# A change to a kernel

A Trainium2 kernel in raw Bass. Each change is traced through the code before it is run; then its result is given, and at the end why.

## The inputs

From the reference program:

~~~python
kernel_name = 'mk_perceiver_d2_seqx_r8_040a48'
~~~

The reference program's inputs, by name, type and shape:

~~~text
x: float32 [16, 64, 128]
ctx_1024: float32 [16, 1601, 128]
L0_xattn_wq: float32 [128, 128]
L0_xattn_bq: float32 [128]
L0_xattn_wk: float32 [128, 128]
L0_xattn_bk: float32 [128]
L0_xattn_wv: float32 [128, 128]
L0_xattn_bv: float32 [128]
L0_xattn_wo: float32 [128, 128]
L0_xattn_bo: float32 [128]
L0_attn_W_KQV: float32 [384, 128]
L0_attn_W_O: float32 [128, 128]
L0_ffn_router_w: float32 [8, 128]
L0_ffn_w1: float32 [128, 1024]
L0_ffn_w2: float32 [1024, 128]
L1_xattn_ln1_w: float32 [128]
L1_xattn_ln1_b: float32 [128]
L1_xattn_ln2_w: float32 [128]
L1_xattn_ln2_b: float32 [128]
L1_xattn_Wq: float32 [128, 1024]
L1_xattn_Wkv: float32 [128, 2048]
L1_xattn_Wo: float32 [1024, 128]
L1_attn_time_decay: float32 [16, 1]
L1_attn_time_first: float32 [16, 1]
L1_attn_time_mix: float32 [1, 1, 128]
L1_attn_Wk: float32 [128, 128]
L1_attn_Wv: float32 [128, 128]
L1_attn_Wr: float32 [128, 128]
L1_attn_Wo: float32 [128, 128]
L1_ffn_w1: float32 [128, 512]
L1_ffn_b1: float32 [512]
L1_ffn_w2: float32 [512, 128]
L1_ffn_b2: float32 [128]
~~~

## The kernel

This version passes the check below. Parts that the changes do not touch are left out, as marked.

~~~python
import math
from contextlib import ExitStack
import concourse.bass as bass
from concourse import mybir
ALU = mybir.AluOpType
ACT = mybir.ActivationFunctionType
AX_X = mybir.AxisListType.X
F32 = mybir.dt.float32
F32R = mybir.dt.float32r
U32 = mybir.dt.uint32
P = 128
D = 128
BATCH, SEQ, CTX = 16, 64, 1601
TOKENS = BATCH * SEQ
TOK_TILES = TOKENS // P
HEADS = 16
PAIRS = HEADS // 2
QUAD = 4
QUADS = PAIRS // QUAD
FULL = CTX // P
TAIL = CTX - FULL * P
BANK = 512
# ... lines 23 to 43 left out
    def sem(name):
        made.append(nc.alloc_semaphore(tag + name, num=FIRST_SEMAPHORE + len(made)))
        return made[-1]
# ... lines 47 to 71 left out
def attend(nc, g, lay, ctx):
    tag = lay.tag
    def sb(name, shape, dt=F32):
        return ctx.enter_context(nc.sbuf_tensor(tag + name, shape, dt))
    sem = semaphores_of_part(nc, ctx, tag)
# ... lines 77 to 107 left out
    own.sb, own.sem, own.score_ps, own.turn_ps = sb, sem, score_ps, turn_ps
# ... lines 109 to 130 left out
    def _(pool):
        def make_diag(q, taken):
# ... lines 133 to 138 left out
            nc.gpsimd.tensor_tensor(diag[:], ident.unsqueeze(1).broadcast_to([P, QUAD, P]),
                                    rden[:].unsqueeze(2).broadcast_to([P, QUAD, P]), ALU.mult).then_inc(diag_done, 1)
# ... lines 141 to 156 left out
    def _(pe):
# ... lines 158 to 185 left out
        def body(k, kind):
            for s in range(SLOTS):
# ... lines 188 to 193 left out
                for c in range(CHUNKS):
                    if before and c % 2 == 0:
                        pe.wait_ge(exp_done, (pair - 1) * 2 + c // 2 + 1)
                    place, cols = slice(places[c], places[c] + widths[c]), slice(starts[c], starts[c] + widths[c])
                    passes = lay.score_passes(m, u, j)
                    for i, (queries, keys_t) in enumerate(passes):
                        mm = nc.tensor.matmul(score_ps[:, place], queries, keys_t[:, cols], start=(i == 0), stop=(i == len(passes) - 1))
# ... lines 201 to 232 left out
    def _(act):
# ... lines 234 to 256 left out
        def body(k, kind):
            for s in range(SLOTS):
# ... lines 259 to 268 left out
                for c, cols in enumerate(exps_of):
                    nc.scalar.activation(prob[s % 2][:, probs_of[c]], score_ps[:, cols], ACT.Exp, bias=neg_max[:, s % 2:s % 2 + 1],
# ... lines 271 to 364 left out
ONES_AT = 96
STACK_ROWS = ONES_AT + QUAD
# ... lines 367 to 384 left out
    octet, at = divmod(STEPS * n + s + 3, STEPS)
    return [("max", octet + 1, i) for i in range(2 * at, min(2 * at + 2, UNITS))] if octet + 1 < OCTETS else []
def small_product_at(n, s):
    if s == 2 and n > 0:
        return ("den", n - 1)
    if s == 4 and n + 1 < OCTETS:
        return ("shift", n + 1)
    return None
def first_sides():
    return [("max", 0, i) for i in range(UNITS)] + [("shift", 0)]
def number_sides():
    sides = first_sides()
    for n in range(OCTETS):
        for s in range(STEPS):
            sides += max_units_at(n, s) + ([small_product_at(n, s)] if small_product_at(n, s) else [])
    sides.append(("den", OCTETS - 1))
    return {side: i for i, side in enumerate(sides)}
def cross_attention_0(nc, g, dram):
    SCALE = E0 ** -0.5
    GROUPS = 2 * QUADS
    LATE_AT = OCTETS // 2
    tiles = [(P if t < FULL else TAIL, P * t) for t in range(TILES_A)]
    step_tiles = [tiles[2 * s:2 * s + 2] for s in range(STEPS)]
    widths = [min(BANK, CTX - BANK * c) for c in range(CHUNKS)]
    number, side_number = number_jobs_0(), number_sides()
    with ExitStack() as ctx:
        def sb(name, shape, dt=F32):
            return ctx.enter_context(nc.sbuf_tensor("a_" + name, shape, dt))
        sem = semaphores_of_part(nc, ctx, "a_")
        xn = g.fold_raw[:, 0:TOK_TILES, :]
        xn_t = g.fold_raw[:, TOK_TILES:2 * TOK_TILES, :].rearrange("p n k -> p (n k)")
        stats, mean_var = sb("stats", [P, TOK_TILES, 6]), sb("mean_var", [P, TOK_TILES, 2])
        rstd, half = sb("rstd", [P, TOK_TILES]), sb("half", [P, TOK_TILES])
        wq3 = sb("wq3", [P, GROUPS, 3, 32])
        wk, bk, wv = sb("wk", [P, D]), sb("bk", [P, 1]), sb("wv", [P, D])
# ... lines 420 to 428 stand in the diff
        k_hi, k_lo = sb("k_hi", [P, CTX], F32R), sb("k_lo", [P, CTX], F32R)
        ctx_hi, ctx_lo = (sb(n, [P, SPLIT_CHUNKS * BANK], F32R) for n in ("ctx_hi", "ctx_lo"))
        wk_hi, wk_lo = sb("wk_hi", [P, D], F32R), sb("wk_lo", [P, D], F32R)
        stack = sb("stack", [STACK_ROWS, 2, GROUPS, CTX + 1], F32R)
        val = [sb(f"val{m}", [P, TILES_A, PAIRS, V_COLS]) for m in range(2)]
        prob = [sb(f"prob{i}", [P, 2, BANK]) for i in range(3)]
        chunk_max, neg_max = sb("chunk_max", [P, QUAD, CHUNKS]), sb("neg_max", [P, QUAD])
        raw = [sb(f"raw{i}", [P, P]) for i in range(2)]
        rden = [sb(f"rden{i}", [P, P]) for i in range(2)]
        st_ps = [ctx.enter_context(nc.psum_tensor(f"a_st_ps{i}", [P, 2, BANK], F32)) for i in range(2)]
        side_ps = [ctx.enter_context(nc.psum_tensor(f"a_side_ps{i}", [P, BANK], F32)) for i in range(2)]
# ... lines 440 to 445 stand in the diff
        bqs_done, bias_made, bias_wide, wo_masked = (sem(n) for n in ("bqs_done", "bias_made", "bias_wide", "wo_masked"))
        q_bd_done, k_high, scored, exp_done, pv_done = (sem(n) for n in ("q_bd_done", "k_high", "scored", "exp_done", "pv_done"))
        stacked = [sem(f"stacked{u}") for u in range(QUADS)]
        side_ready, side_taken, neg_done = (sem(n) for n in ("side_ready", "side_taken", "neg_done"))
        pv_taken, heads_done = (sem(n) for n in ("pv_taken", "heads_done"))
        job_ready, job_taken = sem("job_ready"), sem("job_taken")
        k_loaded, q_loaded = sem("k_loaded"), sem("q_loaded")
        first_turned, first_ctx_t, first_made, first_low = ([sem(f"{what}{b}") for b in range(2)] for what in ("first_turned", "first_ctx_t", "first_made", "first_low"))
        first_values, first_taken = sem("first_values"), sem("first_taken")
        wk_high, wk_split, ctx_high, ctx_split = (sem(n) for n in ("wk_high", "wk_split", "ctx_high", "ctx_split"))
        ctx.enter_context(nc.allow_non_contiguous_dma(reason="vectors: one element per partition"))
        block = ctx.enter_context(nc.Block())
        ident = g.consts[:, C_IDENT:C_IDENT + P]
        def wait_ready(engine, job):
            engine.wait_ge(job_ready, number[job] + 1)
        def wait_context_turned(engine, b):
            if b < 2:
                engine.wait_ge(first_turned[b], CHUNKS)
            else:
                wait_ready(engine, ("ctx_t", 3, b))
        def wait_keys_done(engine, b):
            if b < 2:
                engine.wait_ge(first_low[b], CHUNKS)
            else:
                engine.wait_ge(job_taken, number["k", 3, b] + 1)
        def wait_values_done(engine, b):
            if b < 1:
                engine.wait_ge(first_taken, CHUNKS)
            else:
                engine.wait_ge(job_taken, number["v", 3, b] + 1)
        def wait_side_taken(engine, side):
            engine.wait_ge(side_taken, side_number[side] + 1)
        def octet_of(n):
            b, u = divmod(n, QUADS)
# ... lines 480 to 489 left out
        def _(sp):
# ... lines 491 to 495 left out
            def stack_part(b, group, i):
                part = (k_hi, k_lo, k_hi)[i]
                sp.dma_start(stack[32 * i:32 * i + 32, b % 2, group, 0:CTX].bitcast(F32), part[32 * group:32 * group + 32, :].bitcast(F32)).then_inc(stacked[group // 2], 16)
# ... lines 499 to 517 left out
            for i in range(3):
                sp.dma_start(bq3[32 * i:32 * i + 32, :], dram.L0_xattn_bq.rearrange("(v r) -> r v", v=GROUPS)).then_inc(q_loaded, 16)
                sp.dma_start(wq3[:, :, i, :], dram.L0_xattn_wq.rearrange("d (v r) -> d v r", v=GROUPS)).then_inc(q_loaded, 16)
            sp.dma_start(wv[:], dram.L0_xattn_wv).then_inc(weights_loaded, 16)
            for i in range(3):
                sp.dma_start(block_of[32 * i:32 * i + 32, :], dram.consts[0:32, C_QUADROWS:C_QUADROWS + QUAD]).then_inc(weights_loaded, 16)
            sp.dma_start(g.rest_0[4][:], dram.L0_xattn_bo.partition_broadcast(P)).then_inc(weights_loaded, 16)
            sp.wait_ge(zeroed, 5)
            for j in range(QUAD):
                sp.dma_start(bv_rows[32 * j:32 * j + 16, :],
                             dram.L0_xattn_bv.rearrange("(u j r) -> j r u", u=QUADS, j=QUAD)[j]).then_inc(weights_loaded, 16)
                sp.dma_start(wo_rows[32 * j:32 * j + 16, :, :],
                             dram.L0_xattn_wo.rearrange("(u j r) n -> j r u n", u=QUADS, j=QUAD)[j]).then_inc(weights_loaded, 16)
            for b in range(BATCH):
                if b + 1 < BATCH:
                    wait_context_turned(sp, b)
                    load_ctx(b + 1)
                if b == 0:
                    stack_first_keys()
                    continue
                wait_keys_done(sp, b)
                for u in range(QUADS):
                    if b >= 2:
                        sp.wait_ge(scored, STEPS * (2 * (b - 2) + u + 1))
                    stack_keys(b, u)
                if b == 1:
                    load_rest_0(sp, g, dram, rest_loaded)
                if b == 6:
                    sp.wait_ge(q_split, 2 * GROUPS)
                    load_fold_weights(sp, g, dram, rest_loaded)
            sp.wait_ge(rest_loaded, LOADS_0)
        N_WEIGHTS = 16 * (1 + 3 + 1 + 2 * QUAD)
        @block.gpsimd
        def _(pool):
            def block_diagonal(n):
# ... lines 553 to 561 stand in the diff
                nc.gpsimd.tensor_tensor(g.act_t[:, u, :, b * SEQ:b * SEQ + SEQ], raw[n % 2][:].rearrange("p (i q) -> p i q", i=2),
                                        rden[n % 2][:].rearrange("p (i q) -> p i q", i=2), ALU.mult).then_inc(heads_done, 1)
            def split_context(c, b):
                cols = quad_chunk(c, CTX)
                pool.wait_ge(job_taken, number["ctx_t", c, b] + 1)
                if b > 2:
                    pool.wait_ge(job_ready, number["k", c, b - 1] + 1)
                nc.gpsimd.tensor_copy(ctx_hi[:, cols], ctx_t[:, cols]).then_inc(ctx_high, 1)
                pool.wait_ge(ctx_high, SPLIT_CHUNKS * (b - 2) + c + 1)
                nc.gpsimd.tensor_tensor(ctx_lo[:, cols], ctx_t[:, cols], ctx_hi[:, cols].bitcast(F32), ALU.subtract).then_inc(ctx_split, 1)
            nc.gpsimd.memset(half[:], -0.5).then_inc(zeroed, 1)
            nc.gpsimd.memset(bv_rows[:], 0.0).then_inc(zeroed, 1)
            nc.gpsimd.memset(wo_rows[:], 0.0).then_inc(zeroed, 1)
            for m in range(2):
                nc.gpsimd.memset(val[m][:, :, :, 16:V_COLS], 1.0).then_inc(zeroed, 1)
            pool.wait_ge(eps, 1)
            pool.wait_ge(zeroed, 5)
# ... lines 579 to 587 stand in the diff
            nc.gpsimd.tensor_copy(wk_hi[:], wk[:]).then_inc(wk_high, 1)
            pool.wait_ge(wk_high, 1)
            nc.gpsimd.tensor_tensor(wk_lo[:], wk[:], wk_hi[:].bitcast(F32), ALU.subtract).then_inc(wk_split, 1)
            for n in range(OCTETS):
                if n % 2 == 0 and n // 2 + 2 < BATCH:
                    for c in range(SPLIT_CHUNKS):
                        split_context(c, n // 2 + 2)
                if n + 4 == LATE_AT:
                    pool.wait_ge(q_split, 2 * GROUPS)
                if n + 4 < OCTETS:
                    block_diagonal(n + 4)
                heads_out(n)
        @block.tensor
        def _(pe):
            def scores(n, s):
                b, u, m = octet_of(n)
                t = n * STEPS + s
                if t >= 2:
# ... lines 606 to 613 stand in the diff
                                                q_bd[m][:, 2 * u + v].rearrange("p h q -> p (h q)"), start=True, stop=True)
                last.then_inc(scored, 1)
            def side_product(side):
                what, n = side[:2]
                b, u, m = octet_of(n)
                number = side_number[side]
                bank = side_ps[number % 2]
                if number >= 2:
# ... lines 622 to 634 stand in the diff
                    else:
                        for j in range(QUAD):
                            last = of_pair(bank[:, 66 * j:66 * j + 66], j, slice(3 * BANK, CTX + 1))
                elif what == "shift":
                    pe.wait_ge(neg_done, n + 1)
                    last = nc.tensor.transpose(bank[0:QUAD, 0:P], neg_max[:], ident)
                else:
                    pe.wait_ge(pv_taken, n + 1)
                    last = nc.tensor.matmul(bank[:, 0:P], g.consts[:, C_DENROW:C_DENROW + P], raw[n % 2][:], start=True, stop=True)
                last.then_inc(side_ready, 1)
            def weigh_values(t):
                n, s = divmod(t, STEPS)
                b, u, m = octet_of(n)
                pe.wait_ge(exp_done, t + 1)
                if s == 0:
                    wait_values_done(pe, b)
                    if n:
                        pe.wait_ge(pv_taken, n)
                for i, (rows, _) in enumerate(step_tiles[s]):
                    for j in range(QUAD):
                        last = nc.tensor.matmul(pv_ps[32 * j:32 * j + V_COLS, 0:P], val[m][0:rows, 2 * s + i, QUAD * u + j, :],
                                                prob[t % 3][0:rows, i, P * j:P * j + P], start=(2 * s + i == 0), stop=(2 * s + i == FULL))
                last.then_inc(pv_done, 1)
            def scratch_job(job):
                if not job:
                    return
                what, j = job[0], number[job]
                if j:
                    pe.wait_ge(job_taken, j)
                else:
                    pe.wait_ge(wo_masked, 3)
                if what == "ctx_t":
                    c, b = job[1:]
                    if c == 0:
# ... lines 669 to 671 left out
                elif what == "k":
                    c, b = job[1:]
                    cols = quad_chunk(c, CTX)
                    if c < SPLIT_CHUNKS:
                        pe.wait_ge(wk_split, 1)
                        pe.wait_ge(ctx_split, SPLIT_CHUNKS * (b - 2) + c + 1)
                        for i, (weights, keys) in enumerate(((wk_hi, ctx_hi), (wk_hi, ctx_lo), (wk_lo, ctx_hi))):
                            last = nc.tensor.matmul(scratch[:, 0:widths[c]], weights[:], keys[:, cols], start=(i == 0), stop=(i == 2))
                    else:
                        last = nc.tensor.matmul(scratch[:, 0:widths[c]], wk[:], ctx_t[:, cols], start=True, stop=True)
                elif what == "q":
                    last = nc.tensor.matmul(scratch[0:ONES_AT], wq3[:, job[1]].rearrange("p i r -> p (i r)"), xn_t[:, BANK:2 * BANK], start=True, stop=True)
# ... lines 684 to 693 left out
                nc.tensor.matmul(bank[:, 0:widths[c]], wk[:], ctx_t[:, quad_chunk(c, CTX)], start=True, stop=True).then_inc(first_made[b], 1)
            def make_values(c):
                for i, (rows, col) in enumerate(tiles[4 * c:4 * c + 4]):
                    last = nc.tensor.matmul(value_bank(c)[0:rows, P * i:P * i + D], ctx_t[:, col:col + rows], wv[:], start=True, stop=True)
                last.then_inc(first_values, 1)
            def turn_tokens(i):
                pe.wait_ge(xn_done, i + 1)
                nc.tensor.transpose(context_bank(i // 4)[:, P * (i % 4):P * (i % 4) + P], xn[:, i, :], ident).then_inc(xn_turned, 1)
            sides = first_sides()
            pe.wait_ge(loaded, 32)
            pe.wait_ge(ctx_loaded, 32)
            turn_context(0, 0, context_bank(0))
            turn_context(0, 1, context_bank(1))
            pe.wait_ge(k_loaded, 32)
            for c in range(2):
                make_keys(0, c, key_bank(c))
                turn_context(0, 2 + c, context_bank(2 + c))
            make_keys(0, 2, key_bank(2))
            for i in range(4):
                turn_tokens(i)
            make_keys(0, 3, key_bank(3))
            pe.wait_ge(q_loaded, 96)
            pe.wait_ge(xn_t_done, 1)
            for v in range(GROUPS):
                if v >= 2:
                    pe.wait_ge(first_low[0], v - 1)
                nc.tensor.matmul(q_bank(v)[0:ONES_AT], wq3[:, v].rearrange("p i r -> p (i r)"), xn_t[:, 0:BANK], start=True, stop=True).then_inc(q_proj, 1)
            for i in range(4, TOK_TILES):
                turn_tokens(i)
            pe.wait_ge(weights_loaded, N_WEIGHTS)
            for c in range(2):
                pe.wait_ge(first_low[0], c + 3)
                make_values(c)
            make_values(2)
# ... lines 728 to 733 stand in the diff
            pe.wait_ge(ctx_loaded, 64)
            for c in range(CHUNKS):
                pe.wait_ge(first_taken, c + 1)
                turn_context(1, c, value_bank(c))
                side_product(sides[5 + c])
            for c in range(CHUNKS):
                if c >= 2:
                    pe.wait_ge(first_ctx_t[1], c - 1)
                make_keys(1, c, key_bank(c))
                side_product(sides[9 + c])
            pe.wait_ge(bias_wide, 1)
            pe.wait_ge(first_ctx_t[1], 3)
            for u in range(QUADS):
                mm = nc.tensor.matmul(scratch[:, 0:D], bv_wide[:, u], wo_rows[:, u], start=(u == 0), stop=(u == QUADS - 1))
            mm.then_inc(bias_made, 1)
            for side in sides[UNITS:]:
                side_product(side)
            pe.wait_ge(ones_set, 1)
            pe.wait_ge(pv_cleared, 1)
            pe.wait_ge(first_low[1], CHUNKS)
            for n in range(OCTETS):
                for s in range(STEPS):
                    scores(n, s)
                    for side in max_units_at(n, s):
                        side_product(side)
                    if s == 0 and n:
                        weigh_values(n * STEPS - 1)
                    elif s % 2 == 0 and s:
                        weigh_values(n * STEPS + s - 2)
                        weigh_values(n * STEPS + s - 1)
                    if small_product_at(n, s):
                        side_product(small_product_at(n, s))
                    scratch_job(job_at(n, s))
# ... lines 767 to 769 left out
        def _(act):
# ... lines 771 to 781 left out
            def take(job):
# ... lines 783 to 793 left out
                elif what == "q":
                    act.wait_ge(q_split, GROUPS + c - 1)
                    nc.scalar.activation(q_raw[c % 2][:], scratch[0:ONES_AT], ACT.Identity, bias=bqs[:, c:c + 1], scale=SCALE).then_inc(job_taken, 1)
# ... lines 797 to 820 left out
            for v in range(GROUPS):
# ... lines 822 to 824 left out
                nc.scalar.activation(q_raw[v % 2][:], q_bank(v)[0:ONES_AT], ACT.Identity, bias=bqs[:, v:v + 1], scale=SCALE).then_inc(q_done, 1)
# ... lines 826 to 845 left out
        def _(dve):
            def take_side(side):
# ... lines 848 to 850 left out
                bank = side_ps[number % 2]
                dve.wait_ge(side_ready, number + 1)
                if what == "max":
                    i = side[2]
                    if i == 0 and n:
                        dve.wait_ge(neg_done, n)
                    if i < 3 * QUAD:
                        out, rows = chunk_max[:, i // 3, i % 3:i % 3 + 1], bank[:]
                    else:
                        out = chunk_max[:, :, 3]
                        rows = bank[:, 0:66 * QUAD].rearrange("p (j k) -> p j k", j=QUAD)[:, :, 0:TAIL]
                    nc.vector.reduce_max(out, rows, AX_X).then_inc(side_taken, 1)
                    if i == UNITS - 1:
                        dve.wait_ge(side_taken, number + 1)
                        if n:
                            dve.wait_ge(side_ready, side_number["shift", n - 1] + 1)
                        nc.vector.tensor_reduce(neg_max[:], chunk_max[:], AX_X, ALU.max, negate=True).then_inc(neg_done, 1)
                elif what == "shift":
                    if n >= 4:
                        dve.wait_ge(scored, STEPS * (n - 3))
                    one = g.consts[0:QUAD, C_IDENT:C_IDENT + QUAD].unsqueeze(2).broadcast_to([QUAD, QUAD, P])
                    nc.vector.tensor_tensor(q_bd[m][ONES_AT:STACK_ROWS, 2 * u:2 * u + 2].rearrange("p v (j h) q -> p (v j) (h q)", j=2),
                                            bank[0:QUAD, 0:P].unsqueeze(1).broadcast_to([QUAD, QUAD, P]), one, ALU.mult).then_inc(side_taken, 1)
                else:
                    if n >= 2:
                        dve.wait_ge(heads_done, n - 1)
                    nc.vector.reciprocal(rden[n % 2][:], bank[:, 0:P]).then_inc(side_taken, 1)
            def take_keys(job):
                if not job or job[0] != "k":
                    return
                c, b = job[1:]
                cols = quad_chunk(c, CTX)
                dve.wait_ge(k_high, CHUNKS * b + c + 1)
                nc.vector.scalar_tensor_tensor(k_lo[:, cols], scratch[:, 0:widths[c]], bk[:], k_hi[:, cols].bitcast(F32),
# ... lines 885 to 891 stand in the diff
                nc.vector.tensor_tensor(q_st[64:ONES_AT, v, cols], q_raw[i % 2][64:ONES_AT], q_st[64:ONES_AT, v, cols],
                                        ALU.subtract).then_inc(q_split, 1)
            def take_low_keys(b, c, bank):
                cols = quad_chunk(c, CTX)
                dve.wait_ge(k_high, CHUNKS * b + c + 1)
                nc.vector.scalar_tensor_tensor(k_lo[:, cols], bank[:, 0:widths[c]], bk[:], k_hi[:, cols].bitcast(F32),
                                               ALU.add, ALU.subtract).then_inc(first_low[b], 1)
            def normed_tokens(i):
                nc.vector.tensor_scalar(xn[:, i, :], g.x_tok[:, i, :], mean_var[:, i, 0:1], rstd[:, i:i + 1],
                                        ALU.subtract, ALU.mult).then_inc(xn_done, 1)
            def take_turned(c):
                dve.wait_ge(xn_turned, 4 * c + 4)
                nc.vector.tensor_copy(xn_t[:, c * BANK:c * BANK + BANK], context_bank(c)).then_inc(xn_t_done, 1)
            def split_queries(i):
                high_queries(i)
                low_queries(i)
# ... lines 908 to 913 stand in the diff
            dve.wait_ge(stat, TOK_TILES)
            for i in range(TOK_TILES):
                nc.vector.bn_aggr(mean_var[:, i, :], stats[:, i, :]).then_inc(aggr, 1)
            dve.wait_ge(aggr, TOK_TILES)
            nc.vector.tensor_scalar(rstd[:], mean_var[:, :, 1], LN_EPS, None, ALU.add).then_inc(eps, 1)
            dve.wait_ge(rstd_done, 1)
            for i in range(4):
                normed_tokens(i)
            dve.wait_ge(k_loaded, 32)
            take_low_keys(0, 0, key_bank(0))
            take_low_keys(0, 1, key_bank(1))
            take_turned(0)
            take_low_keys(0, 2, key_bank(2))
            take_low_keys(0, 3, key_bank(3))
            dve.wait_ge(q_loaded, 96)
            nc.vector.tensor_scalar(bqs[:], bq3[:], SCALE, None, ALU.mult).then_inc(bqs_done, 1)
            for i in range(4, TOK_TILES):
                normed_tokens(i)
            for i in range(GROUPS):
                dve.wait_ge(q_done, i + 1)
                split_queries(i)
                if i == 1:
                    take_turned(1)
            dve.wait_ge(weights_loaded, N_WEIGHTS)
            nc.vector.tensor_copy(bv_wide[:], bv_rows[:].unsqueeze(2).broadcast_to([P, QUADS, P])).then_inc(bias_wide, 1)
            for side in sides[0:10]:
                take_side(side)
            for c in range(CHUNKS):
                take_low_keys(1, c, key_bank(c))
                if c < 3:
                    take_side(sides[10 + c])
            dve.wait_ge(first_ctx_t[1], CHUNKS)
            nc.vector.memset(pv_ps[:], 0.0).then_inc(pv_cleared, 1)
            take_side(sides[UNITS])
            for i in range(2):
                nc.vector.tensor_scalar(g.wo_half[:, :, i, :], wo_rows[:], g.consts[:, C_HALFROWS + i:C_HALFROWS + i + 1], None,
                                        ALU.mult).then_inc(wo_masked, 1)
# ... lines 951 to 954 left out
            for n in range(OCTETS):
                for s in range(STEPS):
# ... lines 957 to 961 left out
                    if n in (2, 4, 6, 8) and s == 4:
                        dve.wait_ge(job_taken, number["q", n // 2 - 1, 0] + 1)
                        high_queries(GROUPS + n // 2 - 1)
                    if n in (2, 4, 6, 8) and s == 5:
                        low_queries(GROUPS + n // 2 - 1)
# ... lines 967 to 973 left out
    def sb(name, shape, dt=F32):
        return ctx.enter_context(nc.sbuf_tensor(tag + name, shape, dt))
# ... lines 976 to 979 left out
    sem = semaphores_of_part(nc, ctx, tag)
# ... lines 981 to 1016 left out
def load_rest_1(sp, g, dram, loaded):
    raw, mix, decay_in, first_in, w1, b1, w2, b2 = g.rest_1
    for dst, src in ((raw[:, 0, :], dram.L1_attn_Wk), (raw[:, 1, :], dram.L1_attn_Wv),
                     (raw[:, 2, :], dram.L1_attn_Wr), (raw[:, 3, :], dram.L1_attn_Wo),
                     (mix[:], dram.L1_attn_time_mix.rearrange("a b d -> d (a b)")),
                     (decay_in[:], dram.L1_attn_time_decay.broadcast_to([HEADS, E0])),
                     (first_in[:], dram.L1_attn_time_first.broadcast_to([HEADS, E0])),
# ... lines 1024 to 1031 left out
def rest_of_layer_0(nc, g, dram):
# ... lines 1033 to 1035 left out
    with ExitStack() as ctx:
        def sb(name, shape, dt=F32):
            return ctx.enter_context(nc.sbuf_tensor("b_" + name, shape, dt))
        def two(name, shape, dt=F32):
            return [sb(f"{name}{j}", shape, dt) for j in range(2)]
        sem = semaphores_of_part(nc, ctx, "b_")
# ... lines 1042 to 1049 left out
        k_bd, q_bd = sb("k_bd", [P, 2, 4, SEQ]), sb("q_bd", [P, 2, 4, SEQ])
# ... lines 1051 to 1079 left out
        half_set, scale_set, rounded, biased, ones_set = (sem(n) for n in ("half_set", "scale_set", "rounded", "biased", "ones_set"))
        projected, x1_done, xa_done, xa_turned, xa_copied = (sem(n) for n in ("projected", "x1_done", "xa_done", "xa_turned", "xa_copied"))
        qk_done, v_done, rot1_done, rot2_done, v_bd_done = (sem(n) for n in ("qk_done", "v_done", "rot1_done", "rot2_done", "v_bd_done"))
        kq_done, k_bd_done, q_bd_done, scored = (sem(n) for n in ("kq_done", "k_bd_done", "q_bd_done", "scored"))
# ... lines 1084 to 1096 left out
        TURNED = 3 * PAIRS
        GROUPS = TURNED // 4
# ... lines 1099 to 1134 left out
        def _(pool):
# ... lines 1136 to 1138 left out
            def context_factors():
# ... lines 1140 to 1143 left out
                nc.gpsimd.tensor_tensor(first.shift[:], first.shift[:], first.rstd[:], ALU.mult).then_inc(c_shift, 1)
            def centred_context():
                pool.wait_ge(c_shift, 1)
                for i in range(FULL + 1):
                    rows = key_tiles[i][0]
                    nc.gpsimd.tensor_scalar(first.ctx[0:rows, i, :], first.ctx[0:rows, i, :], first.rstd[0:rows, i:i + 1],
                                            first.shift[0:rows, i:i + 1], ALU.mult, ALU.add).then_inc(c_centred, 1)
            def weighted_context(c):
                n, rows, tiles = (4, P, slice(4 * c, 4 * c + 4)) if c < 3 else (1, TAIL, slice(FULL, FULL + 1))
                w, bias = (v[0:rows].unsqueeze(1).broadcast_to([rows, n, D]) for v in (first.weight, first.bias))
                pool.wait_ge(c_loaded, 64)
                pool.wait_ge(c_centred, 4 * c + n)
                nc.gpsimd.tensor_tensor(first.ctx[0:rows, tiles, :], first.ctx[0:rows, tiles, :], w, ALU.mult).then_inc(c_weighted, 1)
# ... lines 1157 to 1162 left out
            def split_first_queries():
                pool.wait_ge(q_copied, 4)
                mine = q_out[0][:, 0].rearrange("p h q -> p (h q)")
                nc.gpsimd.tensor_copy(first.q_hi[:], mine).then_inc(c_q_high, 1)
                pool.wait_ge(c_q_high, 1)
                nc.gpsimd.tensor_tensor(first.q_lo[:], mine, first.q_hi[:].bitcast(F32), ALU.subtract).then_inc(c_q_split, 1)
# ... lines 1169 to 1178 left out
            nc.gpsimd.tensor_scalar(scaled[:], g.consts[:, C_QUADROWS:C_QUADROWS + 4], SCALE, None, ALU.mult).then_inc(scale_set, 1)
# ... lines 1180 to 1183 left out
            for j in range(2):
                nc.gpsimd.tensor_copy(v_bd[j][:].rearrange("p g h n -> p (g h) n")[:, :, 16:18],
                                      g.consts[:, C_PAIRROWS + 7:C_PAIRROWS + 9].unsqueeze(1).broadcast_to([P, 16, 2])).then_inc(ones_set, 1)
            pool.wait_ge(half_set, 1)
            root(0, 0)
            nc.gpsimd.tensor_tensor(g.x_tok[:, 1:TOK_TILES, :], g.x_tok[:, 1:TOK_TILES, :],
                                    bo[:].unsqueeze(1).broadcast_to([P, TOK_TILES - 1, D]), ALU.add).then_inc(biased, 1)
            for t in range(LAST + 1):
                a, b, c, e = tiles_at(t)
                if a is not None:
                    pool.wait_ge(rot1_done, a + 1)
                    pool.wait_ge(rot2_done, a + 1)
                    if a:
                        pool.wait_ge(k_bd_done, a)
                        pool.wait_ge(q_bd_done, a)
# ... lines 1199 to 1202 left out
                    nc.gpsimd.tensor_tensor(q_bd[:], kq[:, 2:4, :].unsqueeze(2).broadcast_to([P, 2, 4, SEQ]),
                                            g.consts[:, C_GROUPROWS:C_GROUPROWS + 4].unsqueeze(1).unsqueeze(3).broadcast_to([P, 2, 4, SEQ]),
                                            ALU.mult).then_inc(q_bd_done, 1)
# ... lines 1206 to 1209 left out
                if c is not None:
                    pool.wait_ge(xc_done, c + 1)
                    nc.gpsimd.tensor_tensor(lat_w[:], xc[:], ln2_w[:], ALU.mult).then_inc(latw_done, 1)
# ... lines 1213 to 1235 left out
        def _(pe):
# ... lines 1237 to 1263 left out
            def fold(i):
                if i < 2:
                    for k in range(2):
                        pe.wait_ge(f_copied[k], GROUPS // 2)
# ... lines 1268 to 1279 left out
            for t in range(LAST + 1):
# ... lines 1281 to 1368 left out
                if a is not None:
                    pe.wait_ge(k_bd_done, a + 1)
                    pe.wait_ge(q_bd_done, a + 1)
                    if a == 0:
                        pe.wait_ge(rounded, 2)
                    for i in range(2):
                        if b is not None:
                            pe.wait_ge(p_copied, 2 * b + i + 1)
                        nc.tensor.matmul(s_ps[:, i], ident_r[:], causal_r[:].unsqueeze(1).broadcast_to([P, 8, SEQ]), start=True, stop=False)
                        for r in range(2):
                            mm = nc.tensor.matmul(s_ps[:, i, 256 * r:256 * r + 256], q_bd[:, i, 2 * r:2 * r + 2, :].rearrange("p r q -> p (r q)"),
# ... lines 1380 to 1516 left out
        def _(dve):
            tt, ts, stt, reduce = nc.vector.tensor_tensor, nc.vector.tensor_scalar, nc.vector.scalar_tensor_tensor, nc.vector.tensor_reduce
            cos, sin = (g.consts[:, col:col + SEQ].unsqueeze(1).broadcast_to([P, 4, SEQ]) for col in (C_COS, C_SIN))
            iota = g.consts[:, C_IOTA:C_IOTA + EXPERTS]
            def statistics(i, n, rows, gain, floor):
# ... lines 1522 to 1525 left out
                ts(eps[i][:], mean_var[i][:, 1:2], gain, floor, ALU.mult, ALU.add).then_inc(eps_done[i], 1)
            def normalise(i, n, out, rows, done):
                dve.wait_ge(rstd_done[i], n + 1)
                ts(out, rows, mean_var[i][:, 0:1], rstd[i][:], ALU.subtract, ALU.mult).then_inc(done, 1)
            def context_statistics():
# ... lines 1531 to 1541 left out
                ts(first.shift[:], first.mean_var[:, :, 0], -1.0, None, ALU.mult).then_inc(c_eps, 1)
            def low_keys(c):
                cols = slice(BANK * c, BANK * c + keys_end[c])
                dve.wait_ge(c_x_high, c + 1)
                tt(first.x_lo[:, cols], first_keys_bank(c)[:, 0:keys_end[c]], first.x_hi[:, cols].bitcast(F32), ALU.subtract).then_inc(c_x_low, 1)
# ... lines 1547 to 1574 left out
            for t in range(LAST + 1):
# ... lines 1576 to 1579 left out
                if b is not None:
# ... lines 1581 to 1583 left out
                    tt(sc[:], s_ps[:].rearrange("p i (h k) -> p (i h) k", k=SEQ), top[:].unsqueeze(2).broadcast_to([P, HEADS, SEQ]),
# ... lines 1585 to 1598 left out
                if c is not None:
# ... lines 1600 to 1614 left out
                    ts(share[:], best[:, 0:2], total[:], None, ALU.mult).then_inc(share_done, 1)
                    dve.wait_ge(share_done, n)
                    dve.wait_ge(placef_done, n)
                    ts(cw1[:], iota, place_f[:, 0:1], share[:, 0:1], ALU.is_equal, ALU.mult).then_inc(cw1_done, 1)
                    ts(cw[:], iota, place_f[:, 1:2], share[:, 1:2], ALU.is_equal, ALU.mult).then_inc(cw1_done, 1)
# ... lines 1620 to 1624 left out
                if a is not None:
# ... lines 1626 to 1628 left out
                    tt(rot1[:], qk_ps[:, 0:256].rearrange("p (m q) -> p m q", q=SEQ), cos, ALU.mult).then_inc(rot1_done, 1)
                    tt(rot2[:], qk_ps[:, 256:512].rearrange("p (m q) -> p m q", q=SEQ), sin, ALU.mult).then_inc(rot2_done, 1)
                    dve.wait_ge(v_done, a + 1)
                    if a == 0:
                        dve.wait_ge(ones_set, 2)
                    if a >= 2:
                        dve.wait_ge(weighed, a - 1)
                    tt(v_bd[a % 2][:].rearrange("p g h n -> p (g h) n")[:, :, 0:16], v_ps.rearrange("p (m n) -> p m n", n=16),
                       g.consts[:, C_PAIRROWS:C_PAIRROWS + 16].unsqueeze(1).broadcast_to([P, 16, 16]), ALU.mult).then_inc(v_bd_done, 1)
# ... lines 1638 to 1644 left out
                    tt(k_bd[:], kq[:, 0:2, :].unsqueeze(2).broadcast_to([P, 2, 4, SEQ]),
                       scaled[:].unsqueeze(1).unsqueeze(3).broadcast_to([P, 2, 4, SEQ]), ALU.mult).then_inc(k_bd_done, 1)
                if b is not None:
# ... lines 1648 to 1654 left out
                    for i in range(2):
# ... lines 1656 to 1658 left out
                        tt(attn[rows].rearrange("p m (h n) -> p m h n", h=2), pv[:, :, 0:16].rearrange("p m (h n) -> p m h n", h=2),
                           rden[rows].unsqueeze(3).broadcast_to([SEQ, PAIRS, 2, E0]), ALU.mult).then_inc(attn_done, 1)
                if c is not None:
                    for i in range(EXPERTS):
# ... lines 1663 to 1669 left out
                        stt(g.x_tok[:, c, :], h_ps[:, bank, P * at:P * at + P], cw[:, i:i + 1], (g.x_tok[:, c, :] if i else x2[c % 2][:]),
                            ALU.mult, ALU.add).then_inc(mixed, 1)
# ... lines 1672 to 1694 left out
GROUPS = 4
DUET = TOK_TILES // GROUPS
def rest_of_layer_1(nc, g, dram, out):
# ... lines 1698 to 1700 left out
    groups = range(GROUPS)
    last = GROUPS - 1
    WIDE = DUET * P
    SEQS = DUET * 2
    with ExitStack() as ctx:
        sb, _, bank, sem, sems = scope(nc, ctx, "d_")
# ... lines 1707 to 1712 left out
        to_left, to_right, seen = sb("to_left", [P, 1]), sb("to_right", [P, 1]), sb("seen", [P, 1])
# ... lines 1714 to 1756 left out
        def _(pe):
# ... lines 1758 to 1809 left out
            pe.wait_ge(s.edges, 2 * GROUPS)
# ... lines 1811 to 1880 left out
        def _(pool):
# ... lines 1882 to 1886 left out
            nc.gpsimd.tensor_scalar(unmix[:], mix[:], -1.0, 1.0, ALU.mult, ALU.add).then_inc(s.unmixed, 1)
# ... lines 1888 to 1900 left out
            nc.gpsimd.tensor_scalar(decay_rows[:], g.consts[:, C_SEQSTART:C_SEQSTART + SEQ + 1].unsqueeze(1).broadcast_to([P, 2 * SEQS, SEQ + 1]),
                                    decay[:], None, ALU.mult).then_inc(s.decay_done, 1)
# ... lines 1903 to 1905 left out
        def _(dve):
# ... lines 1907 to 1915 left out
            def normalise(n, rows, spread, rstd, norm, rstd_done, norm_done):
                dve.wait_ge(rstd_done, n + 1)
                for t in range(DUET):
                    op = ts(norm[n][:, t], rows[:, t], spread[n][:, t, 0:1], rstd[n][:, t:t + 1], ALU.subtract, ALU.mult)
# ... lines 1920 to 1926 left out
            def products(n):
# ... lines 1928 to 1932 left out
                tt(kv[n][:, 0:SEQS, 1:SEQ + 1], keys, seqs(v_ps, 0), ALU.mult).then_inc(s.kv_done, 1)
            def decayed(n):
                dve.wait_ge(s.kv_done, n + 1)
                nc.vector.tensor_tensor_scan(flat(past[n]), flat(decay_rows), flat(kv[n]), 0.0, ALU.mult, ALU.add).then_inc(s.past_done, 1)
# ... lines 1937 to 1939 left out
                stt(top[n][:], kv[n][:, 0:SEQS, 1:SEQ + 1], first[:], past[n][:, 0:SEQS, 0:SEQ], ALU.mult, ALU.add).then_inc(s.top_done, 1)
# ... lines 1941 to 1944 left out
                stt(top[n][:], gate[n][:], 1.0, top[n][:], ALU.add, ALU.mult).then_inc(s.ratio, 1)
            def mixed(n):
                dve.wait_ge(s.inverse, n + 1)
                dve.wait_ge(s.ratio, n + 1)
                tt(rwkv[n][:], top[n][:], low[n][:], ALU.mult).then_inc(s.rwkv_done, 1)
# ... lines 1950 to 1962 left out
            def lines(n, i):
# ... lines 1964 to 1969 left out
                stt(val[n][:, blocks], rest[n][:, blocks], -4.0, g_right[n][:, blocks], ALU.mult, ALU.mult).then_inc(s.rise_done, 1)
# ... lines 1971 to 1990 left out
            dve.wait_ge(s.edges, 2 * GROUPS)
# ... lines 1992 to 2011 left out
def cross_attention_1(nc, g, dram):
    LAT = FULL + 1
    KEYS = CTX + SEQ
# ... lines 2015 to 2020 left out
    with ExitStack() as ctx:
        t = Named()
        def allocate(own):
# ... lines 2024 to 2030 left out
            t.q_raw = sb("q_raw", [P, HEADS * SEQ])
# ... lines 2032 to 2047 left out
        def load_q(sp, b):
            sp.dma_start(t.q_raw[:], dram.q1[bass.ds(b, 1)].rearrange("o p n -> p (o n)")).then_inc(t.q_loaded, 16)
# ... lines 2050 to 2061 left out
        def split_queries(pool, b, m):
            wait_apart(pool, t.q_loaded, b * 16, t.pool_waits)
            nc.gpsimd.tensor_copy(t.q_hi[m][:], t.q_raw[:]).then_inc(t.q_split, 1)
            pool.wait_ge(t.q_split, 2 * b - 1)
            nc.gpsimd.tensor_tensor(t.q_lo[m][:], t.q_raw[:], t.q_hi[m][:].bitcast(F32), ALU.subtract).then_inc(t.q_split, 1)
        def factors(pool, b):
# ... lines 2068 to 2070 left out
            nc.gpsimd.tensor_tensor(t.shift[:], t.shift[:], t.rstd[:], ALU.mult).then_inc(t.shift_done, 1)
        def centred_rows(eng, ops, b, waits):
            wait_apart(eng, t.shift_done, b, waits)
            for i in range(FULL + 1):
                rows = lay.tiles[i][0]
                ops.tensor_scalar(t.ctx[0:rows, i, :], t.ctx[0:rows, i, :], t.rstd[0:rows, i:i + 1], t.shift[0:rows, i:i + 1],
                                  ALU.mult, ALU.add).then_inc(t.centred, 1)
        def weighted_rows(eng, ops, b, chunks):
            for c in chunks:
# ... lines 2080 to 2082 left out
                w, bias = (v[0:rows].unsqueeze(1).broadcast_to([rows, n, D]) for v in (t.weight, t.bias))
                ops.tensor_tensor(t.ctx[0:rows, tiles, :], t.ctx[0:rows, tiles, :], w, ALU.mult).then_inc(t.weighted, 1)
# ... lines 2085 to 2154 left out
        def split_diag(pool, q, rden, ident, diag_done):
# ... lines 2156 to 2160 left out
            for out, part in ((t.diag_hi, t.rden_hi[:].bitcast(F32)), (t.diag_lo, t.rden_lo[:])):
                last = nc.gpsimd.tensor_tensor(out[:], ident.unsqueeze(1).broadcast_to([P, QUAD, P]),
                                               part.unsqueeze(2).broadcast_to([P, QUAD, P]), ALU.mult)
# ... lines 2164 to 2169 left out
        def score_passes(m, u, j):
            cols = slice(P * (QUAD * u + j), P * (QUAD * u + j) + P)
            return [(t.q_hi[m][:, cols], t.x_hi[m]), (t.q_hi[m][:, cols], t.x_lo[m]), (t.q_lo[m][:, cols], t.x_hi[m])]
        lay.score_passes = score_passes
        def act_take(act, what, m):
            if what[0] == "x_t":
                cols = quad_chunk(what[1], KEYS)
                nc.scalar.activation(t.x_hi[m][:, cols], lay.own.scratch[:, 0:cols.stop - cols.start], ACT.Copy).then_inc(lay.own.half_taken, 1)
        lay.act_start, lay.act_take = (lambda act: None), act_take
        def x_low(dve, c, b, m):
            cols = quad_chunk(c, KEYS)
            dve.wait_ge(lay.own.half_taken, CHUNKS * (b - 1) + c + 1)
            nc.vector.tensor_tensor(t.x_lo[m][:, cols], lay.own.scratch[:, 0:cols.stop - cols.start], t.x_hi[m][:, cols].bitcast(F32),
# ... lines 2183 to 2198 left out
        def means(dve, b, tiles):
# ... lines 2200 to 2203 left out
            if tiles[-1] == FULL:
# ... lines 2205 to 2208 left out
                nc.vector.tensor_scalar(t.shift[:], t.mean_var[:, :, 0], -1.0, None, ALU.mult).then_inc(t.eps, 1)
# ... lines 2210 to 2235 left out
        def dve_finish(dve, q, i, k):
# ... lines 2237 to 2240 left out
            nc.vector.tensor_tensor(t.u_t[:, 8 * u:8 * u + 8, m, :], own.pv_ps[:].rearrange("p (h q) -> p h q", h=8),
                                    own.norm[:].rearrange("p (h q) -> p h q", h=8), ALU.mult).then_inc(own.pv_taken, 1)
# ... lines 2243 to 2270 left out
def build(nc, tensors, consts, out):
# ... lines 2272 to 2292 left out
    with ExitStack() as kept:
        def sb(name, shape, dt=F32):
            return kept.enter_context(nc.sbuf_tensor(name, shape, dt))
# ... lines 2296 to 2298 left out
        with ExitStack() as until_mixed:
            with ExitStack() as layer_0:
                def sb_0(name, shape):
                    return layer_0.enter_context(nc.sbuf_tensor(name, shape, F32, side="right"))
                g.act_t = sb_0("act_t", [P, QUADS, 2, TOKENS])
# ... lines 2304 to 2334 left out
~~~

## The check

Each version is built for the chip and then run in the instruction-level simulator with its race detector on. The run must end, and the outputs must be finite and agree with the reference within bounds. A version can fail by a data race, a semaphore race, a deadlock, NaN or inf, wrong values, a read of memory that it has not written, or a refusal by the build. The simulator fills memory that was never written with NaN and refuses most reads of bytes that still belong to an earlier tile. The race detector takes semaphore waits and drains, with what follows from them, as order. Queue order serves between TensorE's matmuls and transposes, except in the row-tile case below; on another engine it does not order a compute instruction's write after an earlier compute instruction's read, whatever the distance. It also counts as data races, when nothing orders them, two engines on one PSUM bank and 32-partition quadrant, reads included; two matmuls from different row tiles of one tiling mode into one bank and quadrant; and two Pool instructions in which different Q7 cores both read or both write the same 16 partitions, the cores being counted from each operand's start partition. A wait on an engine's compute instruction covers its earlier compute instructions. Most reads of SBUF or PSUM bytes last written under another tensor's name are refused, padding included.

## Change 1, to the kernel above

~~~diff
--- before.py
+++ after.py
@@ -420,9 +420,9 @@
         bq3, bqs = sb("bq3", [ONES_AT, GROUPS]), sb("bqs", [ONES_AT, GROUPS])
         bv_rows = sb("bv_rows", [P, QUADS])
         wo_rows, bv_wide = sb("wo_rows", [P, QUADS, D]), sb("bv_wide", [P, QUADS, P])
-        block_of = sb("block_of", [ONES_AT, QUAD])
+        block_of = sb("block_of", [STACK_ROWS, QUAD])
         q_raw = [g.fold_raw[0:ONES_AT, 16 + 4 * i:20 + 4 * i, :].rearrange("p n k -> p (n k)") for i in range(2)]
-        q_st = sb("q_st", [ONES_AT, GROUPS, TOKENS])
+        q_st = sb("q_st", [STACK_ROWS, GROUPS, TOKENS])
         q_bd = [sb(f"q_bd{m}", [STACK_ROWS, GROUPS, QUAD, SEQ], F32R) for m in range(2)]
         ctx_in = sb("ctx", [P, FULL + 1, D])
         ctx_t = sb("ctx_t", [P, CTX])
@@ -440,6 +440,7 @@
         pv_ps = ctx.enter_context(nc.psum_tensor("a_pv_ps", [P, BANK], F32))
         scratch = ctx.enter_context(nc.psum_tensor("a_scratch", [P, BANK], F32))
         loaded, ctx_loaded, weights_loaded, rest_loaded, zeroed = (sem(n) for n in ("loaded", "ctx_loaded", "weights_loaded", "rest_loaded", "zeroed"))
+        zero_rows = sem("zero_rows")
         pads_set, ones_set, pv_cleared = (sem(n) for n in ("pads_set", "ones_set", "pv_cleared"))
         stat, aggr, eps, rstd_done, xn_done = (sem(n) for n in ("stat", "aggr", "eps", "rstd_done", "xn_done"))
         xn_turned, xn_t_done, q_proj, q_done, q_high, q_split = (sem(n) for n in ("xn_turned", "xn_t_done", "q_proj", "q_done", "q_high", "q_split"))
@@ -553,9 +554,9 @@
                 b, u, m = octet_of(n)
                 if b >= 2:
                     pool.wait_ge(scored, STEPS * (n - 3))
-                mine = q_st[:, 2 * u:2 * u + 2, b * SEQ:b * SEQ + SEQ].unsqueeze(2).broadcast_to([ONES_AT, 2, QUAD, SEQ])
-                which = block_of[:].unsqueeze(1).unsqueeze(3).broadcast_to([ONES_AT, 2, QUAD, SEQ])
-                nc.gpsimd.tensor_tensor(q_bd[m][0:ONES_AT, 2 * u:2 * u + 2], mine, which, ALU.mult).then_inc(q_bd_done, 1)
+                mine = q_st[:, 2 * u:2 * u + 2, b * SEQ:b * SEQ + SEQ].unsqueeze(2).broadcast_to([STACK_ROWS, 2, QUAD, SEQ])
+                which = block_of[:].unsqueeze(1).unsqueeze(3).broadcast_to([STACK_ROWS, 2, QUAD, SEQ])
+                nc.gpsimd.tensor_tensor(q_bd[m][:, 2 * u:2 * u + 2], mine, which, ALU.mult).then_inc(q_bd_done, 1)
             def heads_out(n):
                 b, u, _ = octet_of(n)
                 wait_side_taken(pool, ("den", n))
@@ -579,9 +580,11 @@
             nc.gpsimd.tensor_tensor(rstd[:], rstd[:], half[:], ALU.pow).then_inc(rstd_done, 1)
             pool.wait_ge(weights_loaded, N_WEIGHTS)
             pool.wait_ge(rstd_done, 1)
+            pool.wait_ge(zero_rows, 2)
             for n in range(4):
                 pool.wait_ge(q_split, 2 if n % 2 == 0 else GROUPS)
                 block_diagonal(n)
+            pool.wait_ge(q_bd_done, 4)
             nc.gpsimd.memset(stack[ONES_AT:STACK_ROWS, 1].bitcast(F32), 1.0).then_inc(ones_set, 1)
             pool.wait_ge(ones_set, 2)
             pool.wait_ge(k_loaded, 32)
@@ -606,8 +609,6 @@
                     pe.wait_ge(exp_done, t - 1)
                 if s == 0:
                     wait_side_taken(pe, ("shift", n))
-                    if n == 2:
-                        pe.wait_ge(ones_set, 2)
                 for i, (rows, col) in enumerate(step_tiles[s]):
                     for v in range(2):
                         last = nc.tensor.matmul(st_ps[t % 2][0:rows, i, 256 * v:256 * v + 256], stack[:, m, 2 * u + v, col:col + rows],
@@ -622,13 +623,15 @@
                     pe.wait_ge(side_taken, number - 1)
                 def of_pair(out, j, cols):
                     v = 2 * u + j // 2
-                    return nc.tensor.matmul(out, q_bd[m][0:ONES_AT, v, 2 * (j % 2):2 * (j % 2) + 2, :].rearrange("p h q -> p (h q)"),
-                                            stack[0:ONES_AT, m, v, cols], start=True, stop=True)
+                    return nc.tensor.matmul(out, q_bd[m][:, v, 2 * (j % 2):2 * (j % 2) + 2, :].rearrange("p h q -> p (h q)"),
+                                            stack[:, m, v, cols], start=True, stop=True)
                 if what == "max":
                     i = side[2]
                     if i == 0:
                         pe.wait_ge(q_bd_done, n + 1)
                         pe.wait_ge(stacked[u], 16 * HALF_DMAS * (b + 1))
+                        if n == 2:
+                            pe.wait_ge(ones_set, 2)
                     if i < 3 * QUAD:
                         c = i % 3
                         last = of_pair(bank[:], i // 3, slice(c * BANK, c * BANK + BANK))
@@ -728,6 +731,7 @@
             pe.wait_ge(xn_t_done, 2)
             make_values(3)
             pe.wait_ge(pads_set, 1)
+            pe.wait_ge(ones_set, 1)
             pe.wait_ge(q_done, GROUPS)
             for side in sides[0:5]:
                 side_product(side)
@@ -885,7 +889,7 @@
                                                ALU.add, ALU.subtract).then_inc(job_taken, 1)
             def high_queries(i):
                 v, cols = i % GROUPS, slice(i // GROUPS * BANK, i // GROUPS * BANK + BANK)
-                nc.vector.tensor_copy(q_st[:, v, cols].bitcast(F32R), q_raw[i % 2][:]).then_inc(q_high, 1)
+                nc.vector.tensor_copy(q_st[0:ONES_AT, v, cols].bitcast(F32R), q_raw[i % 2][:]).then_inc(q_high, 1)
             def low_queries(i):
                 v, cols = i % GROUPS, slice(i // GROUPS * BANK, i // GROUPS * BANK + BANK)
                 dve.wait_ge(q_high, i + 1)
@@ -908,6 +912,8 @@
             sides = first_sides()
             nc.vector.memset(stack[0:ONES_AT, :, :, CTX:CTX + 1].bitcast(U32), 0).then_inc(pads_set, 1)
             nc.vector.memset(stack[ONES_AT:STACK_ROWS, 0].bitcast(F32), 1.0).then_inc(ones_set, 1)
+            nc.vector.memset(q_st[ONES_AT:STACK_ROWS], 0.0).then_inc(zero_rows, 1)
+            nc.vector.memset(block_of[ONES_AT:STACK_ROWS], 0.0).then_inc(zero_rows, 1)
             dve.wait_ge(loaded, 32)
             for i in range(TOK_TILES):
                 nc.vector.bn_stats(stats[:, i, :], g.x_tok[:, i, :]).then_inc(stat, 1)
~~~

### Trace

1. Hunks, in order.
 - `block_of` and `q_st` grow from 96 to 100 partitions (`STACK_ROWS = ONES_AT + QUAD`).
 - A semaphore `zero_rows` is added.
 - `block_diagonal` multiplies 100 rows and writes `q_bd[m][:, 2u:2u+2]`, rows 96–99 included.
 - Pool gains `wait_ge(zero_rows, 2)` before the first four block diagonals and `wait_ge(q_bd_done, 4)` before its memset of `stack[96:100, 1]`.
 - `scores` loses the wait on `ones_set` 2 at n == 2.
 - `of_pair` contracts over 100 rows instead of 96, and the max unit with i == 0, n == 2 waits on `ones_set` 2.
 - PE waits on `ones_set` 1 before `sides[0:5]`.
 - `high_queries` writes `q_st[0:ONES_AT, ...]`.
 - DVE gains two memsets of rows 96–99, in `q_st` and `block_of`.

2. Shapes. `q_st[:, 2u:2u+2, 64 cols]` is [100, 2, 64]; `unsqueeze(2)` and the broadcast give [100, 2, 4, 64]. `block_of` [100, 4] becomes [100, 1, 4, 1] and then the same. The destination `q_bd[m][:, 2u:2u+2]` is [100, 2, 4, 64]. In `high_queries` source and destination both have 96 rows and 512 columns; without the slice they would have been 96 against 100. The free sizes are unchanged, and SBUF is reserved by bytes per partition, so space does not grow.

3. Who writes the new rows of the Pool operands? `q_st[96:100]` is cleared across all 4 × 1024 elements, `block_of[96:100]` across its 4. Both are DVE instructions with `.then_inc(zero_rows, 1)`, and Pool waits for 2 before n = 0. Only DVE increments this semaphore, so the wait has a single meaning. The DMAs into `block_of` stop at row 96 (i = 2 gives 64..95), so they do not meet the memset. Late queries land in rows 0–95 only, so columns 512..1023 of rows 96–99 stay zero. Each product there is 0 × 0 = 0, with no NaN.

4. Do the max products keep their value? Rows 96–99 of `stack` hold 1.0 and those of `q_bd` hold 0, so the added terms are 0, provided the max products of octet n see Pool's zeros and not the shift of octet n−4. For n = 4, m = 0, u = 0: Pool's `block_diagonal(4)` rewrites all 100 rows after `scored` ≥ STEPS, and PE's unit i = 0 waits on `q_bd_done` ≥ 5. The shift rows of octet 0 have been replaced by then. The later units follow in TensorE order.

5. DVE's shift also writes `q_bd[m][96:100]`. Can it come before Pool's zeros, or during a max read? For octet n it waits for `side_ready` of the shift. That transpose waits on `neg_done` n+1, which follows `side_taken` for the last max unit. PE waited on `q_bd_done` n+1 before the first max unit, so Pool's write is behind it. The max matmuls precede the shift transpose on PE, and the Trainium skill's "TensorE: Matmul & The Clock Gate" says MATMULs complete in program order, so `side_ready` covers those reads. Neither the write-write nor the write-after-read pair is open.

6. Reverse direction: Pool's `block_diagonal(n+4)` against the shift write and score reads of octet n. Its wait is `scored` ≥ STEPS·(n+1), meaning every score step of octet n is done. `scores(n, 0)` itself waited for `side_taken` of ("shift", n), so DVE's write is covered too. Examples are n = 0, Pool at 4, wait STEPS; n = 10, Pool at 14, wait 11·STEPS. Last, n = 27, gives Pool at 31 with a wait of 28·STEPS. These hold.

7. `stack` rows 96–99 are now read by max products. For m = 0, DVE's memset is the first `ones_set` increment, and PE waits for 1 before `sides[0:5]`. Pad column 1601 is covered in rows 0–95 by `pads_set` and in rows 96–99 by the ones memset. For m = 1, the first octet is n = 2, and its unit i = 0 waits for 2. Octet 3 comes later in the side order. The removed wait in `scores` at n = 2 is implied, since those max products are earlier on PE. The body of the schedule around `max_units_at` is partly left out, but its numbering assumes octet order.

8. Could Pool's `ones_set` increment satisfy the PE wait for 1 in place of DVE's? Pool's memset comes after its wait on `q_split` ≥ 2, a DVE increment issued after DVE's ones memset. A wait on a DVE instruction covers its earlier ones, so the increments are ordered 1, then 2. The wait for 1 always means DVE.

9. Q7 cores. `block_diagonal` starts at partition 0, so rows 96–99 belong to core 6. The memset starts at 96, so by the check's counting core 0 writes them. They are different tensors (`q_bd`, `stack`), yet the check speaks of the same 16 partitions. The new `wait_ge(q_bd_done, 4)` orders the four block diagonals ahead of it; each incremented once, Pool being the only incrementer. After it, `wait_ge(ones_set, 2)` separates it from `wk_hi`. Later block diagonals, `heads_out` and the splits start at partition 0 in the printed lines. The earlier Pool instructions are separated from the memset by the same completion wait.

10. Deadlock? Pool's wait on `zero_rows` depends on early DVE memsets that wait for nothing shown before them. `q_bd_done` 4 needs `q_split` 4, produced by DVE from `q_done`, which precedes any max side. PE's wait at the n = 2 max needs only Pool's memset, which depends on no later PE work. No cycle appears.

11. Legality. Matmul operands with 100 partitions starting at 0 are already used by `scores`; the tile stays at row 0, and the output stays 128 × 512 fp32, one bank. The last chunk writes 66 columns at 66·j, up to 264, also in one bank. DVE memsets start at partition 96, a quadrant start. Pool touches SBUF only. About 54 semaphores can be counted in this part; `FIRST_SEMAPHORE` is left out, and one more is a small growth.

12. Weighing. Each new read has a writer under its own name and a wait. The riskiest access is the max product over `q_bd` rows 96–99, which both Pool and DVE write; `pe.wait_ge(q_bd_done, n + 1)` together with the `scored` and `side_ready` chains closes it. The other delicate place, the Pool memset starting at partition 96, is closed by `pool.wait_ge(q_bd_done, 4)`. The forecast is a pass, with remaining doubt in unprinted lines only.

Verdict before the run: it passes the check (chance of passing: 90 in 100).

### Result

The version passed the check. It also gave the right result on a Trainium2 chip.

## Why change 1 passed

A near version failed with a data race:

~~~text
RaceCondition: Serialization hazard (Pool instruction with Q7 core 6 writing SBUF partitions 96-111 then Pool instruction with Q7 core 0 writing SBUF partitions 96-111): the earlier instruction is Pool instruction #15 and engine Pool is only synchronized with Pool instructions through #11 when the current instruction issues; two Q7 cores both reading, or both writing, the same 16 SBUF partitions at the same time can corrupt data and hang the Pool engine (seen on trn2 hardware). Make the Pool engine wait for the earlier instruction's completion before it issues the current one.
Earlier instruction:
[cut]
~~~

From that version to this one:

~~~diff
--- before.py
+++ after.py
@@ -585,4 +585,5 @@
                 pool.wait_ge(q_split, 2 if n % 2 == 0 else GROUPS)
                 block_diagonal(n)
+            pool.wait_ge(q_bd_done, 4)
             nc.gpsimd.memset(stack[ONES_AT:STACK_ROWS, 1].bitcast(F32), 1.0).then_inc(ones_set, 1)
             pool.wait_ge(ones_set, 2)
@@ -609,6 +610,4 @@
                 if s == 0:
                     wait_side_taken(pe, ("shift", n))
-                    if n == 2:
-                        pe.wait_ge(ones_set, 2)
                 for i, (rows, col) in enumerate(step_tiles[s]):
                     for v in range(2):
@@ -632,4 +631,6 @@
                         pe.wait_ge(q_bd_done, n + 1)
                         pe.wait_ge(stacked[u], 16 * HALF_DMAS * (b + 1))
+                        if n == 2:
+                            pe.wait_ge(ones_set, 2)
                     if i < 3 * QUAD:
                         c = i % 3
~~~

The place most easily broken is Pool's own sequence in the fourth hunk. Each `block_diagonal` now writes `q_bd[m][:, 2 * u:2 * u + 2]`, 100 rows from partition 0, so rows 96–99 belong to Q7 core 6. The memset of `stack[ONES_AT:STACK_ROWS, 1]` starts at partition 96, so core 0 writes it. The tensors differ, but the 16 partitions 96–111 are the same. The rule comes from the message and the check's text. The Trainium skill's GPSIMD Engine Reference agrees that consecutive Pool instructions are no barrier between cores.

`pool.wait_ge(q_bd_done, 4)` closes it. Only the block diagonals increment that semaphore, once each, and four have been issued, so the wait covers them and everything earlier on Pool.

The near version lacks that line. Its message reports core 6 writing, then core 0 writing, with Pool synchronised only through #11 when #15 is the earlier instruction. The printed part of the message names no source lines; #15 is likely the last block diagonal and the later one the memset.

The other differing lines move `pe.wait_ge(ones_set, 2)` from `scores` to the first max unit at n == 2. `of_pair` now reads all rows of `stack`, and `q_bd_done` 3 does not cover the memset, so in the near version that read likely stood unordered too (not run separately).

The trace in hindsight. Step 9 decided it: core 6 against core 0 on partitions 96–111, closed by the wait for four block diagonals. Steps 7 and 8 close the moved wait and fix the order of the two `ones_set` increments. Steps 4 to 6 close the rows that Pool and DVE both write; their thresholds recount as 1, 11 and 28 times `STEPS` for octets 4, 14 and 31.

Step 7 rested partly on `max_units_at`, whose start is left out, and step 11 on the unprinted `FIRST_SEMAPHORE`. The simulator pass settles that the check finds no race, deadlock or build refusal there. The separate chip run gave the right result, which shows no wrong output in that run.

To carry over. When a Pool instruction's row count grows past partition 96, compare its Q7 cores with those of neighbouring Pool instructions that start at 96, and find a completion wait between them even where the tensors differ. When a matmul's contraction rows grow, check that the wait for the new rows' writer stands before the earliest such read.
